# A change to a kernel

A Trainium2 kernel in raw Bass. Each change is traced through the code before it is run; then its result is given, and at the end why.

## The inputs

From the reference program:

~~~python
kernel_name = 'mk_gnn_preln_d1_gnn_r8_b2c915'
_drawn_inputs = setup_inputs
def setup_inputs(seed: int=0):
    np.random.seed(seed)
    _w = jnp.asarray
    def _rec_inputs():
        import jax
        import jax.numpy as jnp
        _gk = jax.random.key(seed)
        x = -0.000202 + 1 * jax.random.normal(jax.random.fold_in(_gk, 1), (6250, 128), jnp.float32)
        src = jax.random.randint(jax.random.fold_in(_gk, 2), (100000,), 0, 6250, jnp.int32)
        dst = jax.random.randint(jax.random.fold_in(_gk, 3), (100000,), 0, 6250, jnp.int32)
        _o = jnp.argsort(dst, stable=True)
        src = src[_o]
        dst = dst[_o]
        edge_attr_128 = 9.41057e-06 + 1 * jax.random.normal(jax.random.fold_in(_gk, 11), (100000, 128), jnp.float32)
        return (x, src, dst, edge_attr_128)
    x, src, dst, edge_attr_128 = _rec_inputs()
    def _L0_gnn_setup():
        import jax, jax.numpy as jnp
        import numpy as np
        ALPHA = 0.2
        N_NODES = 6250
        N_EDGES = 200000
        IN_F = 128
        OUT_F = 128
        key = jax.random.key(seed)
        k1, k2, k3, k4, k5 = jax.random.split(key, 5)
        x = jax.random.normal(k1, (N_NODES, IN_F), dtype=jnp.float32)
        edge = jax.random.randint(k2, (2, N_EDGES), 0, N_NODES, dtype=jnp.int64)
        edge_embed = jax.random.normal(k3, (N_EDGES, OUT_F), dtype=jnp.float32)
        a = jax.random.normal(k4, (OUT_F, IN_F + OUT_F), dtype=jnp.float32) * (1.414 * np.sqrt(2.0 / (OUT_F + IN_F + OUT_F)))
        a_2 = jax.random.normal(k5, (1, OUT_F), dtype=jnp.float32) * (1.414 * np.sqrt(2.0 / (1 + OUT_F)))
        return {'x': x, 'edge': edge, 'edge_embed': edge_embed, 'a': a, 'a_2': a_2}
    _L0_gnn_all = _L0_gnn_setup()
    _L0_gnn_in = {k: v for k, v in _L0_gnn_all.items() if k in ('a', 'a_2')}
    del _L0_gnn_all
    return {'x': x, 'src': src, 'dst': dst, 'edge_attr_128': edge_attr_128, 'L0_gnn_a': _L0_gnn_in['a'], 'L0_gnn_a_2': _L0_gnn_in['a_2']}
def setup_inputs(seed=0):
    import zlib
    import numpy as np
    out = dict(_drawn_inputs(seed))
    spreads = {}
    factors = {}
    for name, (base, spread) in spreads.items():
        noise = np.random.default_rng([zlib.crc32(name.encode()), seed]).standard_normal(out[name].shape)
        drawn = base * np.exp(spread * noise) if base else spread * noise
        out[name] = jnp.asarray(drawn.astype(out[name].dtype))
    for name, factor in factors.items():
        out[name] = (out[name] * factor).astype(out[name].dtype)
    return out
~~~

## The kernel

This version passes the check below. Parts that the changes do not touch are left out, as marked.

~~~python
from contextlib import ExitStack
import numpy as np
import concourse.bass as bass
from concourse import mybir
ALU = mybir.AluOpType
ACT = mybir.ActivationFunctionType
F32 = mybir.dt.float32
BF16 = mybir.dt.bfloat16
I16 = mybir.dt.int16
I32 = mybir.dt.int32
U32 = mybir.dt.uint32
AX_X = mybir.AxisListType.X
ENGINE = mybir.EngineType
P = 128
NODES, EDGES, FEAT = 6250, 100000, 128
EPS = 1e-5
SLOPE = 0.2
TINY = 1e-12
WINDOWS = -(-NODES // P)
BUCKETS = WINDOWS + 1
LAST_ROWS = NODES - (WINDOWS - 1) * P
COLS = EDGES // P
TAIL = EDGES - COLS * P
GT = 8
RG = 7
RT = GT * RG
ROUNDS = -(-(COLS + 1) // RT)
TILES = ROUNDS * RT
GROUPS = ROUNDS * RG
LAST_FULL = COLS - (GROUPS - 1) * GT
CHUNKS = [7, 14, 34, 26, 12, 5]
assert sum(CHUNKS) == GROUPS and RT >= BUCKETS - 1
FIRST_GROUP = [sum(CHUNKS[:c]) for c in range(len(CHUNKS))]
END_GROUP = [sum(CHUNKS[:c + 1]) for c in range(len(CHUNKS))]
NSTEPS = [n + RG for n in CHUNKS]
FIRST_STEP = [sum(NSTEPS[:c]) for c in range(len(CHUNKS))]
STEPS = sum(NSTEPS)
UNITS = STEPS // RG
MAXT = max(CHUNKS) * GT
FULL = len(CHUNKS) - 2
STEP_MASK = (1 << 18) - GT * P
assert STEPS * GT * P <= STEP_MASK and STEPS % RG == 0
SLOTS = 2 * RG
ROW = FEAT + 4
PROB, PLACE = FEAT, FEAT + 1
SPAN = 9
RING = 56
ROWS = 64
SHIFT = 14
EXACT = 1 << 23
NW = 3
FIN_UNITS = -(-WINDOWS // NW)
ADD_LAG = 2
BACKS = RG
PER_BANK = 3
X_PART = 12
LAST_TILES = COLS + 1 - (GROUPS - 1) * GT
NO_CHECK = "the table's entries are clamped on chip"
FETCH = 5
AHEAD = 3
LEAD = RG - 2
PLACE_BUFS = 4
BLOCKS = -(-TILES // P)
PLAN = [
    ("stats",), ("hots", 0), ("dots", 0, 12), ("count", 0), ("dots", 12, 17), ("base", 0), ("dots", 17, WINDOWS), ("nodes",),
    ("feed", 0, 1), ("feed", 1, 5, "hots", 1), ("base", 1), ("feed", 6, 1), ("feed", 7, 6, "self"), ("table", 0),
    ("feed", 13, 7, "hots", 2), ("base", 2), ("feed", 20, 1), ("pairs", 0, 0, 14, 21, 4), ("feed", 29, 4), ("table", 1),
    ("pairs", 1, 0, 21, 33, 4), ("feed", 45, 2), ("feed", 47, 7, "hots", 3), ("base", 3), ("feed", 54, 1), ("table", 2), ("feed", 55, 11),
    ("pairs", 2, 0, 28, 66, 3), ("feed", 78, 2, "hots", 4), ("base", 4), ("feed", 80, 1), ("table", 3),
    ("pairs", 2, 28, 35, 81, 3), ("pairs", 2, 35, 41, 84, 2), ("feed", 86, 2), ("table", 4), ("feed", 88, 3, "hots", 5), ("base", 5),
    ("feed", 91, 1), ("table", 5), ("pairs", 3, 0, 14, 92, 1), ("pairs", 3, 14, 28, 94, 2), ("pairs", 3, 28, 33, 98, 0),
    ("pairs", 4, 0, 19, 98, 0), ("pairs", 5, 0, 12, 98, 0),
]
def ring_slot(g):
    return (g + SHIFT) % RING
def chunk_of(g):
    return max(c for c in range(len(CHUNKS)) if FIRST_GROUP[c] <= g)
def reads_before(g):
    n = 1
    for what, *at in PLAN:
        if what == "feed" and at[2:3] == ["hots"]:
            n += sum(at[0] + j < g for j in range(at[1]))
    return n
def parts_to(c):
    return sum(next((at[1] for what, *at in PLAN if what == "feed" and at[2:] == ["hots", d]), 1) for d in range(c))
def run_feeds(engine, g0, n, feed_group):
    hi = g0 + n - 1
    assert not any(g0 < g <= hi for g in FIRST_GROUP)
    if g0 < RG:
        for g in range(g0, hi):
            feed_group(g, chunk_of(g0))
    elif n > 2:
        with engine.Fori(g0, hi) as g:
            feed_group(g, chunk_of(g0))
    elif n == 2:
        feed_group(g0, chunk_of(g0))
    feed_group(hi, chunk_of(hi + 1))
def share(total, part, parts):
    return range(total * part // parts, total * (part + 1) // parts)
def stretches(c, s0, s1, g0, per):
    whole = (s1 - s0) // RG
    cuts = {0, whole}
    for r in range(whole):
        a, b = s0 + RG * r, s0 + RG * (r + 1)
        ends = b + FETCH > NSTEPS[c] or (c == 0 and a == 0) or c >= FULL
        if ends or any(per and g0 + per * r < g <= g0 + per * (r + 1) for g in [*FIRST_GROUP, GROUPS]):
            cuts |= {r, r + 1}
    cuts = sorted(cuts)
    return list(zip(cuts, cuts[1:])), whole
def run_pairs(engine, c, s0, s1, g0, per, step):
    after = {(j + 1) * RG // per - 1: j for j in range(per)}
    runs, whole = stretches(c, s0, s1, g0, per)
    for lo, hi in runs:
        def body(r):
            for j in range(RG):
                at = FIRST_STEP[c] + s0 + j
                which = s0 + RG * r + j, at % RG, r + at // RG, j < RG - 1
                if j in after:
                    step(c, *which, g0 + per * r + after[j], chunk_of(g0 + per * lo + after[j] + 1))
                else:
                    step(c, *which, None, None)
        if hi - lo == 1:
            body(lo)
        else:
            with engine.Fori(lo, hi) as r:
                body(r)
    left = s1 - s0 - RG * whole
    if left:
        after = {(j + 1) * left // per - 1: j for j in range(per)} if whole == 0 else {}
        for j in range(left):
            at = FIRST_STEP[c] + s0 + RG * whole + j
            which = s0 + RG * whole + j, at % RG, at // RG, j < left - 1
            g = g0 + after[j] if j in after else None
            step(c, *which, g, None if g is None else chunk_of(g + 1))
def dve_hots(c):
    return 6 if c >= FULL else 4
def hot_buffer(k):
    return 2 if k == RG - 1 else k % 2
def gnn_kernel(nc, x, src, edge_attr, a, a_2, out):
    ctx = ExitStack()
    with ctx:
        def sb(name, shape, dt):
            return ctx.enter_context(nc.sbuf_tensor(name, shape, dt))
        def sem(name):
            return ctx.enter_context(nc.semaphore(name))
        ordered = nc.dram_tensor("ordered_rows", [STEPS * GT * P, ROW], F32, kind="Internal").ap()
        self_part = nc.dram_tensor("self_part", [P, WINDOWS * ROW], F32, kind="Internal").ap()
        places = nc.dram_tensor("places", [TILES, P], BF16, kind="Internal").ap()
        feed = sb("feed", [P, SLOTS * GT * ROW], F32)
        back = sb("back", [P, BACKS * GT * ROW], F32)
        acc = sb("acc", [P, (BUCKETS + SPAN - 1) * ROW], F32)
        table = sb("table", [65, STEPS * GT], I32)
        hots = sb("hots", [P, 3 * GT, P], F32)
        place_rows = sb("place_rows", [P, PLACE_BUFS, GT * P], BF16)
# ... lines 155 to 158 left out
        bucket = sb("bucket", [P, TILES], BF16)
        dest = sb("dest", [P, SLOTS * GT], I32)
        junk = sb("junk", [P, GT, P], BF16)
        chosen = sb("chosen", [P, GT, BUCKETS + 1], F32)
# ... lines 163 to 209 left out
        FIN_SLOTS = -(-2 * WINDOWS * FEAT // (GT * BUCKETS))
        LAST_OVER = max(g for g in range(GROUPS) if ring_slot(g) < FIN_SLOTS)
# ... lines 212 to 216 left out
        placeT = hots[:, 20:24, :].bitcast(BF16).rearrange("p c f -> p (c f)")[:, 0:BLOCKS * P]
        stats = feed[:, (SLOTS * GT - 3) * ROW:(SLOTS * GT - 3) * ROW + 6 * WINDOWS]
        psum = ctx.enter_context(nc.psum_tensor("psum", [P, 8 * 512], F32))
        psum_sets = psum[:, 0:6 * 512].rearrange("p (s b f) -> p s b f", s=2, b=3)
        SCORES = 6
        SPARE, FIRST_TILE = 400, 504
        PIECE = 13 * GT
        CONSTS, EDGE_W, NUMBERS, LANES, ZERO = 7, 0, FEAT, 192, 192 + P
        assert FEAT + BUCKETS <= LANES
        assert SPARE >= GT * BUCKETS and SPARE + PIECE <= FIRST_TILE and SPARE + 2 * BUCKETS <= FIRST_TILE and MAXT // GT < ROWS
        def pair_pieces(c):
            npairs = NSTEPS[c] * GT
            return [(lo, min(npairs, lo + PIECE)) for lo in range(0, npairs, PIECE)]
        def pieces_to(c):
            return sum(len(pair_pieces(d)) for d in range(c))
        def bank(b, lo, n, rows=P):
            return psum[0:rows, b * 512 + lo:b * 512 + lo + n]
        names = """a_loaded src_loaded pool_set released landed fed vec hots_made totals_done totals_read rows_known sums_done tiles_done bases_done rank_ready rank_picked rank_summed row_bits dest_done
            place16_done first_done started_done pairs_done table_done place_made placeT_done placeT_copied place_stored
            weights_step weights_copied consts_done stats_done mean_done var_done std_done
            self_done self_copied self_saved parts_done acc_zero
            edge_dots place_hot_done chosen_done extra_set piece_read zed_done node_scores leaky_done prob_done tagged
            dve_hot apart_done act_hot step_done rest_cleared relu_done dots_done first_rows selfT_done selfT_copied self_scaled pool_added rest_zero acc_done inv_done scaledT_done scaledT_copied
            out_ready self_added result_done final_loaded kept_done stored""".split()
        (a_loaded, src_loaded, pool_set, released, landed, fed, vec, hots_made, totals_done, totals_read, rows_known, sums_done, tiles_done, bases_done, rank_ready, rank_picked, rank_summed, row_bits, dest_done,
         place16_done, first_done, started_done, pairs_done, table_done, place_made, placeT_done, placeT_copied, place_stored,
         weights_step, weights_copied, consts_done, stats_done, mean_done, var_done, std_done,
         self_done, self_copied, self_saved, parts_done, acc_zero,
         edge_dots, place_hot_done, chosen_done, extra_set, piece_read, zed_done, node_scores, leaky_done, prob_done, tagged,
         dve_hot, apart_done, act_hot, step_done, rest_cleared, relu_done, dots_done, first_rows, selfT_done, selfT_copied, self_scaled, pool_added, rest_zero, acc_done, inv_done, scaledT_done, scaledT_copied,
         out_ready, self_added, result_done, final_loaded, kept_done, stored) = (sem(n) for n in names)
        x_sem = [sem(f"x{n}") for n in range((WINDOWS - 1) // X_PART + 1)]
        load_sem = [sem(f"load{k}") for k in range(RG)]
        place_sem = [sem(f"place{k}") for k in range(RG)]
        filled = [sem(f"filled{c}") for c in range(len(CHUNKS))]
        scattered = [sem(f"scattered{k}") for k in range(RG)]
        back_sem = [sem(f"back{k}") for k in range(RG)]
        feed_g = feed[:, :].rearrange("p (g r) -> p g r", r=GT * ROW)
        back_g = back[:, :].rearrange("p (g r) -> p g r", r=GT * ROW)
        edge_cols = edge_attr[0:COLS * P, :].rearrange("(p t) f -> p t f", t=COLS)
        ordered_g = ordered.rearrange("(g p u) r -> g p (u r)", p=P, u=GT)
        acc_w = acc[:, :].rearrange("p (w r) -> p w r", r=ROW)
        node_terms = back[:, 0:WINDOWS * FEAT // 2].bitcast(BF16).rearrange("p (w f) -> p w f", f=FEAT)
        fin_x = ring[:, 0:2 * WINDOWS * FEAT].bitcast(F32).rearrange("p (w f) -> p w f", f=FEAT)
        own_rows = feed[:, 0:WINDOWS * FEAT].rearrange("p (w f) -> p w f", f=FEAT)
        assert WINDOWS * FEAT <= RG * GT * ROW and ROUNDS % 2 == 0
        last_T = hots[:, 0:2 * NW, :].rearrange("p (s k) f -> p s k f", s=2)
        def x_windows(dst):
            whole = x[0:(WINDOWS - 1) * P, :].rearrange("(w p) f -> p w f", p=P)
            parts = [(dst[:, w:w + X_PART, 0:FEAT], whole[:, w:w + X_PART, :]) for w in range(0, WINDOWS - 1, X_PART)]
            return parts + [(dst[0:LAST_ROWS, WINDOWS - 1, 0:FEAT], x[(WINDOWS - 1) * P:NODES, :])]
        PRODUCT, ADD = 32, 64
        LAST_WIN, LAST_OUT = (BUCKETS - 1) * ROW, 5 * 512 + (PER_BANK - 1) * (FEAT + 1)
        def load_values(engine, S, what, n, most):
            _, vals = nc.values_load_multi_w_load_instructions(
                table[what:what + 1, bass.ds(S * GT, n)], engines=[engine],
                min_val=0, max_val=most, skip_runtime_bounds_check_because=NO_CHECK)
            return [nc.s_assert_within(v, 0, most, skip_runtime_bounds_check_because=NO_CHECK) for v in vals]
        LAST = len(CHUNKS) - 1
        FINAL_LOADS = (WINDOWS - 1) // X_PART + 1 + 1
        FULL_STEP = FIRST_STEP[FULL]
        def aparts(c, S):
            return (S - FIRST_STEP[c]) * (GT - dve_hots(c)) + sum(NSTEPS[d] * (GT - dve_hots(d)) for d in range(c))
        def scatters(k, c):
            return GT * -(-(END_GROUP[c] - k) // RG) - (GT - LAST_TILES if c == LAST and k == RG - 1 else 0)
        def row_tags(slot):
            return feed_g[:, bass.ds(slot, 1), :].rearrange("p g (u r) -> p (g u) r", r=ROW)
        FILL_AHEAD, HEAD_FILLS = 8, 2
        fill_chunk = [max(c for c in range(len(CHUNKS)) if FIRST_STEP[c] <= RG * u) for u in range(UNITS)]
        fill_at = {(0, 3): 2, (0, 5): 3, (0, 6): 4, (1, 1): 5, (1, 3): 6, (1, 5): 7, (2, 0): 8, (2, 2): 9, (2, 4): 10}
        assert fill_chunk[HEAD_FILLS] == 1 and list(fill_at.values()) == list(range(HEAD_FILLS, 3 + FILL_AHEAD))
        for u in range(3 + FILL_AHEAD, UNITS):
            assert RG * (u - FILL_AHEAD) <= FIRST_GROUP[fill_chunk[u]] and u - FILL_AHEAD < ROUNDS - 2
        block = ctx.enter_context(nc.Block())
        @block.sync
        def _(sp):
            def load(g, slot, k):
                sp.dma_start(row_tags(slot)[:, :, 0:FEAT], edge_cols[:, bass.ds(g * GT, GT), :])\
                  .then_inc(load_sem[k], 16)
            def load_places(g, k):
                rows = places[bass.ds(g * GT, GT), :].rearrange("(a t) p -> a (t p)", a=1)
                sp.dma_start(place_rows[:, bass.ds(g % PLACE_BUFS, 1), :].rearrange("p a n -> p (a n)"),
                             rows.to_broadcast([P, GT * P])).then_inc(place_sem[k], 16)
            sp.dma_start(src_row[:, 0:COLS], src[0:COLS * P].rearrange("(p t) -> p t", t=COLS)).then_inc(src_loaded, 16)
            sp.wait_ge(pool_set, 1)
            sp.dma_start(src_row[0:TAIL, COLS:COLS + 1],
                         src[COLS * P:EDGES].rearrange("(p t) -> p t", t=1)).then_inc(src_loaded, 16)
            for n, (dst, part) in enumerate(x_windows(acc_w)):
                if dst.shape[0] < P:
                    sp.wait_ge(pool_set, 3)
                sp.dma_start(dst, part).then_inc(x_sem[n], 16)
            def fill(r, c):
                sp.dma_start(ordered_g[bass.ds(r * RG, RG), :, :].rearrange("g p r -> p g r"),
                             empty[:, :, :].to_broadcast([P, RG, GT * ROW])).then_inc(filled[c], 16)
            load(0, 0, 0)
# ... lines 312 to 315 left out
            def announce(r, k):
                sp.wait_ge(load_sem[k], 16 * (r + 1))
                sp.wait_ge(place_sem[k], 16 * (r + 1))
                sp.sem_inc(landed, 1)
            def next_places(r, k):
                sp.wait_ge(place_hot_done, r * RG + k + AHEAD - PLACE_BUFS + 1)
                load_places(r * RG + k + AHEAD, (k + AHEAD) % RG)
            announce(0, 0)
            load_places(AHEAD, AHEAD)
            announce(0, 1)
            for k in range(2, RG):
                load(k, k, k)
            load(RG, RG, 0)
            for g in range(1, RG + LEAD):
                if g + 1 < RG + LEAD:
                    announce((g + 1) // RG, (g + 1) % RG)
                next_places(g // RG, g % RG)
                if g < RG:
                    load(RG + g, RG + g, g)
            def pass_ahead(r, k):
                r, k = r + (k + LEAD) // RG, (k + LEAD) % RG
                announce(r, k)
                if not isinstance(r, int) or r * RG + k + AHEAD < GROUPS:
                    next_places(r, k)
            def later_round(r):
                for k in range(RG):
                    if not isinstance(r, int):
                        if k == 0:
                            fill(r + FILL_AHEAD, c)
                    elif (r, k) in fill_at:
                        fill(fill_at[r, k], fill_chunk[fill_at[r, k]])
                    elif k == 0 and 3 <= r < UNITS - FILL_AHEAD:
                        fill(r + FILL_AHEAD, fill_chunk[r + FILL_AHEAD])
                    sp.wait_ge(scattered[k], 16 * GT * r)
                    load((r + 1) * RG + k, ((r + 1) % 2) * RG + k, k)
                    pass_ahead(r, k)
            for r in range(1, 3):
                later_round(r)
            for c in [*range(1, len(CHUNKS)), None]:
                rounds = [r for r in range(3, ROUNDS - 2) if (fill_chunk + [None] * FILL_AHEAD)[r + FILL_AHEAD] == c]
                if len(rounds) < 3 or c is None:
                    for r in rounds:
                        later_round(r)
                else:
                    with sp.Fori(rounds[0], rounds[-1] + 1) as r:
                        later_round(r)
            sp.wait_ge(leaky_done, LAST_OVER + 1)
            sp.wait_ge(dest_done, LAST_OVER + 1)
            for dst, part in x_windows(fin_x):
                sp.dma_start(dst, part).then_inc(final_loaded, 16)
            own = self_part.rearrange("p (w r) -> p w r", r=ROW)
            r = ROUNDS - 2
            for k in range(RG):
                sp.wait_ge(scattered[k], 16 * GT * r)
                slot = ((r + 1) % 2) * RG + k
                if k < RG - 1:
                    load((r + 1) * RG + k, slot, k)
                else:
                    last = feed_g[:, slot, :].rearrange("p (u r) -> p u r", r=ROW)
                    sp.dma_start(last[:, 0:LAST_FULL, 0:FEAT],
                                 edge_cols[:, COLS - LAST_FULL:COLS, :]).then_inc(load_sem[k], 16)
                    sp.wait_ge(load_sem[k], 16 * (r + 2))
                    sp.dma_start(last[0:TAIL, LAST_FULL, 0:FEAT], edge_attr[COLS * P:EDGES, :]).then_inc(load_sem[k], 16)
                    sp.wait_ge(load_sem[k], 16 * (r + 3))
                pass_ahead(r, k)
            for k in range(LEAD, RG):
                announce(ROUNDS - 1, k)
            def start_chunk(c):
                for k in range(RG):
                    sp.wait_ge(scattered[k], 16 * scatters(k, c))
                for S in range(FIRST_STEP[c], FIRST_STEP[c] + FETCH):
                    k = S % RG
                    sp.wait_ge(step_done, S - RG + 1)
                    sp.dma_start(back_g[:, k:k + 1, :], ordered_g[bass.ds(S, 1), :, :].rearrange("g p r -> p g r")).then_inc(back_sem[k], 16)
            start_chunk(LAST - 1)
            sp.wait_ge(self_saved, 16)
            sp.dma_start(own_rows, own[:, :, 0:FEAT]).then_inc(final_loaded, 16)
            start_chunk(LAST)
            out_w = out[0:(WINDOWS - 1) * P, :].rearrange("(w p) f -> p w f", p=P)
            for i in range(WINDOWS // RG):
                sp.wait_ge(result_done, RG * (i + 1))
                n = RG if i < WINDOWS // RG - 1 else RG - 1
                sp.dma_start(out_w[:, RG * i:RG * i + n, :], fin_x[:, RG * i:RG * i + n, :]).then_inc(stored, 16)
            sp.dma_start(out[(WINDOWS - 1) * P:NODES, :], fin_x[0:LAST_ROWS, WINDOWS - 1, :]).then_inc(stored, 16)
            sp.wait_ge(stored, 16 * (WINDOWS // RG + 1))
        @block.gpsimd
        def _(pool):
            pool.memset(src_row[:, COLS:TILES], WINDOWS * P).then_inc(pool_set, 1)
            pool.memset(acc_w[:, :, FEAT:ROW], 0.0).then_inc(pool_set, 1)
            pool.memset(acc_w[:, WINDOWS - 1, 0:FEAT], 0.0).then_inc(pool_set, 1)
# ... lines 406 to 432 left out
            pool.iota(psum_set[:, (MAXT + RT) // (2 * GT) * 2 * GT:], [[3 * 512, (GT + (MAXT + RT) % (2 * GT)) // GT], [0, GT]],
                      base=0, channel_multiplier=0, allow_small_or_imprecise_dtypes=True).then_inc(pool_set, 1)
            tags = feed[:, :].rearrange("p (n r) -> p n r", r=ROW)
            pool.memset(tags[:, :, FEAT:ROW], 0.0).then_inc(pool_set, 1)
            pool.iota(lanes[:, :], [[1, P]], base=0, channel_multiplier=0,
# ... lines 438 to 444 left out
            pool.affine_select(out=earlier[:, :], in_=earlier[:, :], compare_op=ALU.is_gt, fill=0.0, base=0,
                               pattern=[[1, ROWS]], channel_multiplier=-1).then_inc(extra_set, 1)
            pool.wait_ge(extra_set, 5)
            pool.affine_select(out=pick[:, :], in_=pick[:, :], compare_op=ALU.not_equal, fill=1.0, base=1 - ROWS,
                               pattern=[[0, ROWS]], channel_multiplier=1).then_inc(extra_set, 1)
            def scatter_round(r, parity):
                for k in range(RG):
                    slot = parity * RG + k
                    first = isinstance(r, int) and r == 0 and k == 0
                    if not first:
                        pool.wait_ge(fed, r * RG + k + 1)
                    if not isinstance(r, int) or r > 0:
                        pool.wait_ge(scattered[k], r * (16 * GT))
                    if isinstance(r, int) and r * RG + k in FIRST_GROUP:
                        of = FIRST_GROUP.index(r * RG + k)
                        pool.wait_ge(filled[of], 16 * fill_chunk.count(of))
                    pool.sem_inc(released, 1)
                    for u in range(LAST_TILES if isinstance(r, int) and r == ROUNDS - 1 and k == RG - 1 else GT):
                        n = slot * GT + u
                        if first and u < GT - 1:
                            pool.wait_ge(first_rows, u + 1)
                        elif first:
                            pool.wait_ge(fed, 1)
                        pool.indirect_dma_start(
                            out=ordered, out_offset=bass.IndirectOffsetOnAxis(ap=dest[:, n:n + 1], axis=0),
                            in_=feed[:, n * ROW:(n + 1) * ROW], in_offset=None,
                        ).then_inc(scattered[k], 16)
            r = 0
            while r < ROUNDS:
                run = 0
                while r + run < ROUNDS - 1 and not any(RG * (r + run) <= g < RG * (r + run + 1) for g in FIRST_GROUP):
                    run += 1
                if r % 2 == 0 and run >= 4:
                    with pool.Fori(r // 2, (r + run) // 2) as i:
                        scatter_round(2 * i, 0)
                        scatter_round(2 * i + 1, 1)
                    r += run // 2 * 2
                else:
                    scatter_round(r, r % 2)
                    r += 1
            pool.wait_ge(final_loaded, 16 * FINAL_LOADS)
            for n in range(1, FIN_UNITS, 2):
                at = slice(NW * n, NW * n + NW)
                pool.wait_ge(self_scaled, n // 2 * NW + NW)
                pool.tensor_tensor(fin_x[:, at, :], fin_x[:, at, :], own_rows[:, at, :], ALU.add).then_inc(pool_added, 1)
        @block.scalar
        def _(act):
# ... lines 492 to 515 left out
            def fill(r):
                act.dma_start(ordered_g[r * RG:(r + 1) * RG, :, :].rearrange("g p r -> p g r"),
                              empty[:, :, :].to_broadcast([P, RG, GT * ROW])).then_inc(filled[fill_chunk[r]], 16)
            for r in range(HEAD_FILLS):
                fill(r)
            def node_relu():
                act.wait_ge(var_done, 1)
                act.activation(rstd[:, :], moments[:, :, 1], ACT.Sqrt, bias=eps_col[:, :]).then_inc(std_done, 1)
                for w in range(WINDOWS):
                    act.activation(acc[:, w * ROW:w * ROW + FEAT], acc[:, w * ROW:w * ROW + FEAT], ACT.Relu,
                                   bias=moments[:, w, 0:1]).then_inc(relu_done, 1)
            def windows_of(n):
                return slice(NW * n, min(WINDOWS, NW * n + NW))
            def save(n):
                at = windows_of(n)
                act.wait_ge(self_done, n + 1)
                act.copy(acc_w[:, at, 0:FEAT], bank(2 + n % 2, 0, (at.stop - at.start) * P).rearrange("p (k f) -> p k f", f=P))\
                   .then_inc(self_copied, 1)
# ... lines 534 to 548 left out
            def scale_rows(g):
                tags = row_tags(g % SLOTS)
                act.wait_ge(leaky_done, g + 1)
                act.activation(tags[:, :, PROB], leaky[:, bass.ds(g % 2, 1), :].rearrange("p a t -> p (a t)"),
                               ACT.Exp, scale=-1.0).then_inc(prob_done, 1)
                act.activation(tags[:, :, PLACE], place16[:, bass.ds(g * GT, GT)], ACT.Copy).then_inc(tagged, 1)
                act.wait_ge(dest_done, g + 1)
                act.wait_ge(prob_done, g + 1)
                for u in range(GT):
                    emb = tags[:, u, 0:FEAT]
                    last = act.activation(emb, emb, ACT.Copy, scale=tags[:, u, PROB:PROB + 1])
                    if isinstance(g, int) and g == 0 and u < GT - 1:
                        last.then_inc(first_rows, 1)
                last.then_inc(fed, 1)
            def feed_group(g, c):
                if not isinstance(g, int) or g > 0:
                    scale_rows(g - 1)
                if isinstance(g, int) and g == GROUPS - 1:
                    scale_rows(g)
                if isinstance(g, int) and (0, g) in fill_at:
                    fill(fill_at[0, g])
            def read_back(S, k):
                act.dma_start(back_g[:, k:k + 1, :],
                              ordered_g[bass.ds(S, 1), :, :].rearrange("g p r -> p g r")).then_inc(back_sem[k], 16)
            def start_chunk(c):
                if 0 < c < LAST - 1:
                    act.wait_ge(step_done, FIRST_STEP[c] - RG + FETCH)
                for q in range(RG):
                    act.wait_ge(scattered[q], 16 * scatters(q, c))
                if c < LAST - 1:
                    for S in range(FIRST_STEP[c], FIRST_STEP[c] + FETCH):
                        read_back(S, S % RG)
            def step(c, s, k, turn):
                S = FIRST_STEP[c] + s
                if not isinstance(S, int) or S >= 2:
                    act.wait_ge(step_done, S - 1)
                if not isinstance(s, int) or s + FETCH < NSTEPS[c]:
                    read_back(S + FETCH, (k + FETCH) % RG)
                act.wait_ge(back_sem[k], 16 * (turn + 1))
                if isinstance(S, int) and S == 0:
                    act.wait_ge(self_saved, 16)
                if not isinstance(S, int) or S > 0:
                    act.wait_ge(act_hot, S)
                tags = back_g[:, k, :].rearrange("p (u r) -> p u r", r=ROW)
# ... lines 593 to 605 left out
            def paired(c, s, k, turn, more, g, of):
                step(c, s, k, turn)
                if g is not None:
                    feed_group(g, of)
            for what, *at in PLAN:
                if what == "stats":
                    node_relu()
                elif what == "feed" and len(at) > 2:
                    for j in range(at[1]):
                        feed_group(at[0] + j, None)
                        for n in share(FIN_UNITS, j, at[1]) if at[2] == "self" else ():
                            self_unit(n)
                elif what == "feed":
                    run_feeds(act, *at[:2], feed_group)
                elif what == "pairs":
                    if at[1] == 0:
                        start_chunk(at[0])
# ... lines 623 to 635 left out
        def _(pe):
# ... lines 637 to 651 left out
            def hots_of(g, u, n):
                return hots_ring[:, bass.ds(ring_slot(g), 1), u * BUCKETS:(u + n) * BUCKETS]
            def totals(c, part, parts, g=None):
                if g is not None:
                    pe.wait_ge(rank_picked, g + 1)
                todo = share(CHUNKS[c], part, parts)
                for n in todo:
                    pe.wait_ge(hots_made, FIRST_GROUP[c] + n + 1)
                    last = pe.matmul(bank(SCORES, 0, GT * BUCKETS, ROWS), slide[:, ROWS - n:2 * ROWS - n],
                                     hots_of(FIRST_GROUP[c] + n, 0, GT).rearrange("p a n -> p (a n)"),
                                     start=n == todo[0], stop=n == todo[-1])
                last.then_inc(totals_done, 1)
            def base_sums(c):
                pe.wait_ge(rows_known, parts_to(c + 1))
                if c == 0:
                    pe.wait_ge(extra_set, 6)
                n = CHUNKS[c]
                pe.matmul(bank(SCORES, SPARE, BUCKETS, n), earlier[0:n, 0:n], group_rows[0:n, :], start=True, stop=True)
                pe.matmul(bank(SCORES, SPARE + BUCKETS, BUCKETS, n), every[0:n, 0:n], group_rows[0:n, :], start=True, stop=True)                  .then_inc(sums_done, 1)
            def block_ranks(g, c):
                if isinstance(g, int) and g == FIRST_GROUP[c]:
                    pe.wait_ge(bases_done, c + 1)
                if not isinstance(g, int) or g > 0:
                    pe.wait_ge(chosen_done, g)
                group = pick[:, bass.ds(g - FIRST_GROUP[c], 1)].to_broadcast([ROWS, P])
                for part in range(2):
                    pe.matmul(bank(SCORES, 0, GT * BUCKETS), group,
# ... lines 679 to 685 left out
            def table_sums(c):
                pe.wait_ge(bases_done, c + 1)
                pe.matmul(bank(SCORES, FIRST_TILE, 1, BUCKETS), tiles_before[0:1, c % 2, :], ident[0:1, 0:1], start=True, stop=True)\
                  .then_inc(first_done, 1)
                pe.wait_ge(started_done, c + 1)
                for n, (lo, hi) in enumerate(pair_pieces(c)):
                    if n > 0:
                        pe.wait_ge(piece_read, pieces_to(c) + n)
                    pe.matmul(bank(SCORES, SPARE, hi - lo, 65), ones_bf[0:BUCKETS, 0:65], started[:, lo:hi],
                              start=True, stop=True).then_inc(pairs_done, 1)
            def self_product(n):
                pe.wait_ge(selfT_copied, n + 1)
                if n >= 2:
                    pe.wait_ge(self_copied, n - 1)
                for k in range(min(WINDOWS, NW * n + NW) - NW * n):
                    last = pe.matmul(bank(2 + n % 2, k * P, P), last_T[:, n % 2, k, :], A1w[:, :], start=True, stop=True)
                last.then_inc(self_done, 1)
            def self_unit(n):
                if n == 0:
                    pe.wait_ge(relu_done, WINDOWS)
                if n >= 2:
                    pe.wait_ge(selfT_copied, n - 1)
                for k, w in enumerate(range(NW * n, min(WINDOWS, NW * n + NW))):
                    last = pe.transpose(bank(n % 2, k * P, P), acc_w[:, w, 0:FEAT], ident[:, :])
                last.then_inc(selfT_done, 1)
                if n > 0:
                    self_product(n - 1)
                if n == FIN_UNITS - 1:
                    self_product(n)
            def look_up(g):
                pe.wait_ge(place_hot_done, g + 1)
                pe.wait_ge(rank_picked, g + 1)
                if isinstance(g, int):
                    pe.wait_ge(totals_read, reads_before(g))
                for u in range(GT):
                    for part in range(3):
                        last = pe.matmul(bank(SCORES, u * BUCKETS, BUCKETS), place_hot[:, u * P:(u + 1) * P],
                                         score_parts[:, part, :], start=part == 0, stop=part == 2)
                last.then_inc(node_scores, 1)
            def feed_group(g, c, sort=None):
                if not isinstance(g, int) or g < GROUPS - 1:
                    block_ranks(g + 1, c)
                    if sort is not None:
                        totals(*sort, g + 1)
                    look_up(g + 1)
            ahead = []
            def step(c, s, k, turn, more, g, of):
                S = FIRST_STEP[c] + s
                if g is not None and (not isinstance(g, int) or g < GROUPS - 1):
                    block_ranks(g + 1, of)
                outs = ahead.pop() if ahead else load_values(ENGINE.PE, S, PRODUCT, GT, LAST_OUT)
                if not isinstance(S, int) or S >= 2:
                    pe.wait_ge(acc_done, S - 1)
                if isinstance(S, int) and S == 0:
                    pe.wait_ge(rest_zero, 1)
                pe.matmul(psum_sets[:, bass.ds(S % 2, 1), 0, 0:PER_BANK * (FEAT + 1)], zeros[:, 0:P], zeros[:, :],
                          start=True, stop=False, skip_group_check=True)
                for u in range(GT):
# ... lines 744 to 759 left out
            for what, *at in PLAN:
# ... lines 761 to 780 left out
                elif what == "pairs":
                    if at[1] == 0:
                        pe.wait_ge(table_done, at[0] + 1)
                    run_pairs(pe, *at, step)
            pe.wait_ge(acc_done, STEPS)
            def last_products(n):
                pe.wait_ge(scaledT_copied, n + 1)
                if n >= 2:
                    pe.wait_ge(result_done, NW * (n - 1))
                for k in range(min(WINDOWS, NW * n + NW) - NW * n):
                    last = pe.matmul(bank(2 + n % 2, k * P, P), last_T[:, n % 2, k, :], A2T[:, :], start=True, stop=True)
                last.then_inc(out_ready, 1)
# ... lines 793 to 802 left out
        def _(dve):
            made = [0]
            def done(ins):
                made[0] += 1
                ins.then_inc(vec, 1)
                dve.wait_ge(vec, made[0])
# ... lines 809 to 814 left out
            def make_hots(g, n):
                shape = [P, n * GT, BUCKETS]
                dve.tensor_tensor(hots_ring[:, ring_slot(g):ring_slot(g) + n, :].rearrange("p g (t w) -> p (g t) w", w=BUCKETS),
                                  bank(CONSTS, NUMBERS, BUCKETS).rearrange("p (a w) -> p a w", a=1).to_broadcast(shape),
                                  bucket[:, g * GT:(g + n) * GT].rearrange("p (t a) -> p t a", a=1).to_broadcast(shape),
                                  ALU.is_equal).then_inc(hots_made, n)
            def add_totals(c, part):
                n = parts_to(c) + part + 1
                dve.wait_ge(totals_done, n)
                rows = group_rows if part == 0 else more_rows
                dve.tensor_reduce(rows[:, :], bank(SCORES, 0, GT * BUCKETS, ROWS).rearrange("p (u b) -> p b u", u=GT),
                                  axis=AX_X, op=ALU.add).then_inc(totals_read, 1)
                dve.wait_ge(totals_read, n)
                if part == 0:
                    dve.sem_inc(rows_known, 1)
                else:
                    dve.tensor_tensor(group_rows[:, :], group_rows[:, :], more_rows[:, :], ALU.add).then_inc(rows_known, 1)
# ... lines 832 to 849 left out
            def table_chunk(c):
# ... lines 851 to 859 left out
                for n, (lo, hi) in enumerate(pair_pieces(c)):
                    dve.wait_ge(pairs_done, pieces_to(c) + n + 1)
                    dve.tensor_scalar(win[:, lo:hi], bank(SCORES, SPARE, hi - lo, 65), -1.0, None, ALU.add).then_inc(piece_read, 1)
                dve.wait_ge(piece_read, pieces_to(c + 1))
                s0 = FIRST_STEP[c]
# ... lines 865 to 868 left out
                done(dve.tensor_tensor(passed, steps, steps[:, :, 0:1].to_broadcast([65, npairs // GT, GT]), ALU.subtract))
                dve.tensor_scalar(adds[:, :, 0], steps[ADD:ADD + 1, :, 0], row, None, ALU.mult).then_inc(vec, 1)
                dve.tensor_scalar(adds[:, :, 1], passed[ADD:ADD + 1, :, GT - 1], row, None, ALU.mult).then_inc(vec, 1)
                dve.tensor_scalar(wrap, since, float(PER_BANK), float(512 - PER_BANK * wide), ALU.is_ge, ALU.mult)\
                   .then_inc(vec, 1)
# ... lines 874 to 883 left out
            def node_stats():
# ... lines 885 to 900 left out
                dve.scalar_tensor_tensor(out=var, in0=var, scalar=1.0 / FEAT, in1=half_gap, op0=ALU.mult,
                                         op1=ALU.add).then_inc(var_done, 1)
            def node_dots(lo, hi):
                dve.wait_ge(weights_copied, 4)
                for w in range(lo, hi):
                    dve.wait_ge(relu_done, w + 1)
                    dve.scalar_tensor_tensor(out=node_terms[:, w, :], in0=acc[:, w * ROW:w * ROW + FEAT], scalar=1.0,
                                             in1=node_w[:, :], op0=ALU.mult, op1=ALU.mult,
                                             accum_out=score[:, w:w + 1]).then_inc(dots_done, 1)
            def nodes():
                dve.wait_ge(std_done, 1)
                done(dve.reciprocal(rstd[:, :], rstd[:, :]))
                dve.wait_ge(dots_done, WINDOWS)
                full, rest = score[:, :], score_rest[:, 0:WINDOWS]
                done(dve.tensor_tensor(full, full, rstd[:, :], ALU.mult))
                done(dve.tensor_copy(score_parts[:, 0, 0:WINDOWS], full))
                done(dve.tensor_tensor(rest, full, score_parts[:, 0, 0:WINDOWS], ALU.subtract))
                done(dve.tensor_copy(score_parts[:, 1, 0:WINDOWS], rest))
                done(dve.tensor_tensor(rest, rest, score_parts[:, 1, 0:WINDOWS], ALU.subtract))
                dve.tensor_copy(score_parts[:, 2, 0:WINDOWS], rest).then_inc(parts_done, 1)
# ... lines 921 to 939 left out
            def start_places(g):
                dve.wait_ge(landed, g + 1)
                dve.tensor_scalar(place_hot[:, :], place_rows[:, bass.ds(g % PLACE_BUFS, 1), :].rearrange("p a n -> p (a n)"),
                                  lane[:, :], None, ALU.is_equal).then_inc(place_hot_done, 1)
            def pick_ranks(g):
                dve.wait_ge(rank_ready, g + 1)
                dve.tensor_tensor(row_parts[:, :, :], bank(SCORES, 0, GT * BUCKETS).rearrange("p (t w) -> p t w", w=BUCKETS),
                                  hots_ring[:, bass.ds(ring_slot(g), 1), :].rearrange("p a (t w) -> p (a t) w", w=BUCKETS),
                                  ALU.mult).then_inc(rank_picked, 1)
            def edge_dot(g, u):
                dve.scalar_tensor_tensor(out=junk[:, u, :],
                                         in0=feed[:, bass.ds(((g % SLOTS) * GT + u) * ROW, FEAT)],
                                         scalar=1.0, in1=bank(CONSTS, EDGE_W, FEAT), op0=ALU.mult, op1=ALU.mult,
                                         accum_out=chosen[:, u, BUCKETS:BUCKETS + 1]).then_inc(edge_dots, 1)
            def start_group(g, todo=(), c=None, part=None):
                start_places(g)
                for u in range(GT):
                    if u == GT // 2:
                        for h in todo:
                            make_hots(h, 1)
                        pick_ranks(g)
                    edge_dot(g, u)
                    rank_rows(g, u)
                    if todo and u == GT - 2:
                        add_totals(c, part)
# ... lines 965 to 982 left out
            def feed_group(g, c):
                end_group(g)
                if not isinstance(g, int) or g < GROUPS - 1:
                    start_group(g + 1)
            def feed_and_make(g0, n, c):
                for j in range(n):
                    todo = [FIRST_GROUP[c] + i for i in share(CHUNKS[c], j, n)]
                    end_group(g0 + j)
                    start_group(g0 + j + 1, todo, c, j)
# ... lines 992 to 996 left out
                def wait():
                    dve.wait_ge(step_done, S + 1)
                    if not isinstance(S, int) or S > 0:
                        dve.wait_ge(acc_done, S)
# ... lines 1001 to 1012 left out
            def add_back(S):
                if isinstance(S, int) and S >= FULL_STEP:
                    add_step(S, load_values(ENGINE.DVE, S, ADD, 1, LAST_WIN)[0], None)
                else:
                    add_step(S, *load_values(ENGINE.DVE, S, ADD, 2, LAST_WIN))
            def step(c, s, k, turn, more, g, of):
                S = FIRST_STEP[c] + s
# ... lines 1020 to 1066 left out
            for S in range(STEPS - ADD_LAG, STEPS):
                add_back(S)
            dve.wait_ge(acc_done, STEPS)
            total = acc_w[:, 0:WINDOWS, PROB]
            done(dve.tensor_scalar(denom[:, :], total, 0.0, TINY, ALU.is_equal, ALU.mult))
# ... lines 1072 to 1078 left out
            def add_self(n):
                for w in range(NW * n, min(WINDOWS, NW * n + NW)):
                    dve.scalar_tensor_tensor(out=fin_x[:, w, :], in0=own_rows[:, w, :], scalar=kept[:, w:w + 1],
                                             in1=fin_x[:, w, :], op0=ALU.mult, op1=ALU.add).then_inc(self_added, 1)
            def result(n):
                dve.wait_ge(out_ready, n + 1)
                for k, w in enumerate(range(NW * n, min(WINDOWS, NW * n + NW))):
                    if n % 2:
                        dve.wait_ge(pool_added, n // 2 + 1)
                    else:
                        dve.wait_ge(self_added, w - NW * (n // 2) + 1)
                    dve.scalar_tensor_tensor(out=fin_x[:, w, :], in0=bank(2 + n % 2, k * P, P), scalar=inv[:, w:w + 1],
                                             in1=fin_x[:, w, :], op0=ALU.mult, op1=ALU.add).then_inc(result_done, 1)
# ... lines 1092 to 1097 left out
_INS = [("x", F32), ("src", I32), ("edge_attr_128", F32), ("L0_gnn_a", F32), ("L0_gnn_a_2", F32)]
def kernel(x, src, dst, edge_attr_128, L0_gnn_a, L0_gnn_a_2):
# ... lines 1100 to 1104 left out
    for name, dt in _INS:
        arr = np.ascontiguousarray(given[name])
        arrays[f"in_{name}"] = arr
        args.append(nc.dram_tensor(f"in_{name}", arr.shape, dt, kind="ExternalInput").ap())
    args.append(nc.dram_tensor("out_0", (NODES, FEAT), F32, kind="ExternalOutput").ap())
# ... lines 1110 to 1113 left out
~~~

## The check

Each version is built for the chip and then run in the instruction-level simulator with its race detector on. The run must end, and the outputs must be finite and agree with the reference within bounds. A version can fail by a data race, a semaphore race, a deadlock, NaN or inf, wrong values, a read of memory that it has not written, or a refusal by the build. The simulator fills memory that was never written with NaN and refuses most reads of bytes that still belong to an earlier tile. The race detector takes semaphore waits and drains, with what follows from them, as order. Queue order serves between TensorE's matmuls and transposes, except in the row-tile case below; on another engine it does not order a compute instruction's write after an earlier compute instruction's read, whatever the distance. It also counts as data races, when nothing orders them, two engines on one PSUM bank and 32-partition quadrant, reads included; two matmuls from different row tiles of one tiling mode into one bank and quadrant; and two Pool instructions in which different Q7 cores both read or both write the same 16 partitions, the cores being counted from each operand's start partition. A wait on an engine's compute instruction covers its earlier compute instructions. Most reads of SBUF or PSUM bytes last written under another tensor's name are refused, padding included.

## Change 1, to the kernel above

~~~diff
--- before.py
+++ after.py
@@ -61,6 +61,8 @@
 LEAD = RG - 2
 PLACE_BUFS = 4
 BLOCKS = -(-TILES // P)
+ROW_TILES = {66: 57, 75: 66, 84: 75, 93: None}
+ROW_U, BATCH = GT - 1, 8
 PLAN = [
     ("stats",), ("hots", 0), ("dots", 0, 12), ("count", 0), ("dots", 12, 17), ("base", 0), ("dots", 17, WINDOWS), ("nodes",),
     ("feed", 0, 1), ("feed", 1, 5, "hots", 1), ("base", 1), ("feed", 6, 1), ("feed", 7, 6, "self"), ("table", 0),
@@ -248,6 +250,8 @@
         x_sem = [sem(f"x{n}") for n in range((WINDOWS - 1) // X_PART + 1)]
         load_sem = [sem(f"load{k}") for k in range(RG)]
         place_sem = [sem(f"place{k}") for k in range(RG)]
+        row_dest = sem("row_dest")
+        row_sem = {g: sem(f"rows{g}") for g in ROW_TILES}
         filled = [sem(f"filled{c}") for c in range(len(CHUNKS))]
         scattered = [sem(f"scattered{k}") for k in range(RG)]
         back_sem = [sem(f"back{k}") for k in range(RG)]
@@ -278,7 +282,9 @@
         def aparts(c, S):
             return (S - FIRST_STEP[c]) * (GT - dve_hots(c)) + sum(NSTEPS[d] * (GT - dve_hots(d)) for d in range(c))
         def scatters(k, c):
-            return GT * -(-(END_GROUP[c] - k) // RG) - (GT - LAST_TILES if c == LAST and k == RG - 1 else 0)
+            return scatters_in(k, -(-(END_GROUP[c] - k) // RG)) - (GT - LAST_TILES if c == LAST and k == RG - 1 else 0)
+        def scatters_in(k, rounds):
+            return GT * rounds - sum(g % RG == k and g // RG < rounds for g in ROW_TILES)
         def row_tags(slot):
             return feed_g[:, bass.ds(slot, 1), :].rearrange("p g (u r) -> p (g u) r", r=ROW)
         FILL_AHEAD, HEAD_FILLS = 8, 2
@@ -332,6 +338,31 @@
                 next_places(g // RG, g % RG)
                 if g < RG:
                     load(RG + g, RG + g, g)
+            def fetch_places(g):
+                sp.wait_ge(fed, g + 1)
+                at = (g % SLOTS) * GT + ROW_U
+                sp.dma_start(table[0:1, 0:P], dest[:, at:at + 1]).then_inc(row_dest, 16)
+                sp.wait_ge(row_dest, 16 * (list(ROW_TILES).index(g) + 1))
+            def rows_out(g, lo, hi):
+                at = ((g % SLOTS) * GT + ROW_U) * ROW
+                for b in range(lo, hi):
+                    _, rows = nc.values_load_multi_w_load_instructions(
+                        table[0:1, b * BATCH:(b + 1) * BATCH], engines=[ENGINE.SP],
+                        min_val=0, max_val=STEPS * GT * P - 1, skip_runtime_bounds_check_because=NO_CHECK)
+                    for j, row in enumerate(rows):
+                        p = b * BATCH + j
+                        row = nc.s_assert_within(row, 0, STEPS * GT * P - 1, skip_runtime_bounds_check_because=NO_CHECK)
+                        sp.dma_start(ordered[bass.ds(row, 1), :], feed[p:p + 1, at:at + ROW]).then_inc(row_sem[g], 16)
+            def some_rows(i):
+                for g, first in ROW_TILES.items():
+                    if first is not None and i == first:
+                        fetch_places(g)
+                    elif first is not None and first < i <= first + 8:
+                        batches = share(P // BATCH, i - first - 1, 8)
+                        rows_out(g, batches.start, batches.stop)
+            def slot_free(g):
+                if g - SLOTS in ROW_TILES:
+                    sp.wait_ge(row_sem[g - SLOTS], 16 * P)
             def pass_ahead(r, k):
                 r, k = r + (k + LEAD) // RG, (k + LEAD) % RG
                 announce(r, k)
@@ -346,19 +377,17 @@
                         fill(fill_at[r, k], fill_chunk[fill_at[r, k]])
                     elif k == 0 and 3 <= r < UNITS - FILL_AHEAD:
                         fill(r + FILL_AHEAD, fill_chunk[r + FILL_AHEAD])
-                    sp.wait_ge(scattered[k], 16 * GT * r)
+                    sp.wait_ge(scattered[k], 16 * scatters_in(k, r))
+                    slot_free((r + 1) * RG + k)
                     load((r + 1) * RG + k, ((r + 1) % 2) * RG + k, k)
                     pass_ahead(r, k)
+                    some_rows((r - 1) * RG + k)
             for r in range(1, 3):
                 later_round(r)
             for c in [*range(1, len(CHUNKS)), None]:
                 rounds = [r for r in range(3, ROUNDS - 2) if (fill_chunk + [None] * FILL_AHEAD)[r + FILL_AHEAD] == c]
-                if len(rounds) < 3 or c is None:
-                    for r in rounds:
-                        later_round(r)
-                else:
-                    with sp.Fori(rounds[0], rounds[-1] + 1) as r:
-                        later_round(r)
+                for r in rounds:
+                    later_round(r)
             sp.wait_ge(leaky_done, LAST_OVER + 1)
             sp.wait_ge(dest_done, LAST_OVER + 1)
             for dst, part in x_windows(fin_x):
@@ -366,8 +395,9 @@
             own = self_part.rearrange("p (w r) -> p w r", r=ROW)
             r = ROUNDS - 2
             for k in range(RG):
-                sp.wait_ge(scattered[k], 16 * GT * r)
+                sp.wait_ge(scattered[k], 16 * scatters_in(k, r))
                 slot = ((r + 1) % 2) * RG + k
+                slot_free((r + 1) * RG + k)
                 if k < RG - 1:
                     load((r + 1) * RG + k, slot, k)
                 else:
@@ -378,15 +408,21 @@
                     sp.dma_start(last[0:TAIL, LAST_FULL, 0:FEAT], edge_attr[COLS * P:EDGES, :]).then_inc(load_sem[k], 16)
                     sp.wait_ge(load_sem[k], 16 * (r + 3))
                 pass_ahead(r, k)
+                some_rows((r - 1) * RG + k)
             for k in range(LEAD, RG):
                 announce(ROUNDS - 1, k)
             def start_chunk(c):
                 for k in range(RG):
                     sp.wait_ge(scattered[k], 16 * scatters(k, c))
+                for g in ROW_TILES:
+                    if FIRST_GROUP[c] <= g < END_GROUP[c]:
+                        sp.wait_ge(row_sem[g], 16 * P)
                 for S in range(FIRST_STEP[c], FIRST_STEP[c] + FETCH):
                     k = S % RG
                     sp.wait_ge(step_done, S - RG + 1)
                     sp.dma_start(back_g[:, k:k + 1, :], ordered_g[bass.ds(S, 1), :, :].rearrange("g p r -> p g r")).then_inc(back_sem[k], 16)
+            fetch_places(93)
+            rows_out(93, 0, P // BATCH)
             start_chunk(LAST - 1)
             sp.wait_ge(self_saved, 16)
             sp.dma_start(own_rows, own[:, :, 0:FEAT]).then_inc(final_loaded, 16)
@@ -454,12 +490,14 @@
                     if not first:
                         pool.wait_ge(fed, r * RG + k + 1)
                     if not isinstance(r, int) or r > 0:
-                        pool.wait_ge(scattered[k], r * (16 * GT))
+                        pool.wait_ge(scattered[k], 16 * scatters_in(k, r))
                     if isinstance(r, int) and r * RG + k in FIRST_GROUP:
                         of = FIRST_GROUP.index(r * RG + k)
                         pool.wait_ge(filled[of], 16 * fill_chunk.count(of))
                     pool.sem_inc(released, 1)
                     for u in range(LAST_TILES if isinstance(r, int) and r == ROUNDS - 1 and k == RG - 1 else GT):
+                        if u == ROW_U and isinstance(r, int) and r * RG + k in ROW_TILES:
+                            continue
                         n = slot * GT + u
                         if first and u < GT - 1:
                             pool.wait_ge(first_rows, u + 1)
@@ -474,7 +512,7 @@
                 run = 0
                 while r + run < ROUNDS - 1 and not any(RG * (r + run) <= g < RG * (r + run + 1) for g in FIRST_GROUP):
                     run += 1
-                if r % 2 == 0 and run >= 4:
+                if r % 2 == 0 and run >= 4 and not any(RG * r <= g < RG * (r + run) for g in ROW_TILES):
                     with pool.Fori(r // 2, (r + run) // 2) as i:
                         scatter_round(2 * i, 0)
                         scatter_round(2 * i + 1, 1)
@@ -575,6 +613,9 @@
                     act.wait_ge(step_done, FIRST_STEP[c] - RG + FETCH)
                 for q in range(RG):
                     act.wait_ge(scattered[q], 16 * scatters(q, c))
+                for g in ROW_TILES:
+                    if FIRST_GROUP[c] <= g < END_GROUP[c]:
+                        act.wait_ge(row_sem[g], 16 * P)
                 if c < LAST - 1:
                     for S in range(FIRST_STEP[c], FIRST_STEP[c] + FETCH):
                         read_back(S, S % RG)
~~~

### Trace

1. The diff, in order.
- Constants: `ROW_TILES = {66: 57, 75: 66, 84: 75, 93: None}`, `ROW_U` = 7, `BATCH` = 8.
- Semaphores `row_dest` and four `row_sem`.
- `scatters` is rebuilt on `scatters_in`, which subtracts one per row tile of the lane.
- SP helpers: `fetch_places` (DMA from `dest` to `table[0:1, 0:P]`), `rows_out` (register loads, then one-row DMAs from `feed` to `ordered`), `some_rows`, `slot_free`.
- `later_round`: new `scattered` value, `slot_free`, `some_rows`; the SP `Fori` becomes unrolled rounds.
- Round 12 gets the same treatment. `start_chunk` on SP waits `row_sem`. Group 93 is fetched and written after the rounds.
- Pool: new `scattered` values, tile 7 skipped in the four groups, a condition on its `Fori`.
- ACT `start_chunk` waits `row_sem`.

2. Constants. COLS = 781, ROUNDS = 14, GROUPS = 98, LAST_TILES = 6. FIRST_GROUP = 0, 7, 21, 55, 81, 93; NSTEPS = 14, 21, 41, 33, 19, 12; FIRST_STEP = 0, 14, 35, 76, 109, 128; STEPS = 140, UNITS = 20. Row tiles by (round, lane): 66 = (9, 3), 75 = (10, 5), 84 = (12, 0), 93 = (13, 2). Semaphores: 73 names, 39 in lists, 5 new, 117 in all, against the 256 on the core, of which some are reserved.

3. Does `scattered` still add up? Lane 3: Pool adds 8 DMAs per round, 7 in round 9. `scatters_in(3, 10)` = 80 - 1 = 79. `scatters(3, 3)`: (81-3)/7 rounds up to 12, 96 - 1 = 95, including group 80. `scatters(2, 4)`: 13 rounds, and 93//7 = 13 is not below 13, so 104. `scatters(6, 5)`: 112 - 2 = 110. All match the increments.

4. Could `g // RG < rounds` receive a symbolic round? On SP every round is now an int. On Pool, a run starting at round 2 has length 1, at 4 length 3 (group 55 is in round 7), at 8 length 3 (group 81 is in round 11), at 12 length 1. No run reaches 4, so no Pool `Fori` exists. The unrolled SP rounds 3 to 11 take the branch `3 <= r < UNITS - FILL_AHEAD` (12) and issue fills 11 to 19 with the same chunks as before.

5. Do the indices of `some_rows` cover every batch? i = (r-1)*7+k. Group 66: fetch at i = 57, batches 0-1 at 58, 14-15 at 65. Group 75: fetch at 66, batches at 67 to 74. Group 84: fetch at 75 (r = 11, k = 5), batches at 76 to 83, and i = 83 is the last of round 12. Sixteen batches of 8 give 128 rows and 2048 on each `row_sem`.

6. Deadlock at a fetch? At i = 57 SP waits `fed` 67, having announced groups through i + 12 = 69 and loaded through 71. At 66: `fed` 76, announced 78. At 75: `fed` 85, announced 87, and Pool's wait for `filled[4]` at group 81 is met by fills issued in rounds 8 to 10. Group 93 is fetched after all 98 are announced. No cycle appears in the printed lines.

7. Reuse of `feed` and `dest`. `slot_free(i + 14)` looks at group i: at i = 66 all rows of 66 were issued by 65, and at 75 those of 75 by 74. Group 80's announcement follows, so later ACT and DVE writes to that slot sit behind `landed`. `own_rows` covers 6272 columns, slots 0 to 5, including group 84's slot 0; its DMA follows `start_chunk(LAST - 1)`, which waits `row_sem[84]`. Slot 9 of group 93 is outside it.

8. Who writes the bytes fetched? `fed` at g+1 follows ACT's `dest_done` wait and its tag and row writes, so both source buffers are ordered. The fetch writes `table` row 0, columns 0 to 127; the other printed loads name rows 32 and 64. The three refetches follow SP's register loads, whose values have already addressed issued DMAs. The [128,1] to [1,128] copy has equal element counts; no printed line shows a shape test.

9. The destination `ordered` is first filled from `empty`, and a scattered row must land after that fill. Pool closes this with `pool.wait_ge(filled[of], 16 * fill_chunk.count(of))` at each first group. `rows_out` moves some rows to SP, and no SP line waits on `filled`. Is there a transitive path? For 66 and 75 (chunk 3), yes: at i = 55 SP waits `scattered[6]` through round 7, which holds group 55, issued by Pool after its `filled[3]` wait.

10. Group 84, chunk 4. At i = 76 SP's `scattered` waits reach group 76, short of 81. The printed lines show no wait on `released`, so this case stays open.

11. Group 93, chunk 5. `fill_chunk`: unit 19 (steps 133 to 139) starts at 133 ≥ 128 and counts in `filled[5]`, issued by SP in round 11, k = 0. Chunk 5 owns steps 128 to 139, so 7 of its 12 steps lie in that fill. Pool waits `filled[5]` only at group 93, after `pool.wait_ge(fed, 94)`. SP's `fetch_places(93)` waits exactly `fed` 94, on which Pool's wait depends; so it cannot imply that wait. DVE cannot have required the 94th `released` for dest of 93 either: Pool increments it after `fed` 94, which itself needs `dest_done` 94. SP's `scattered` waits stop at group 83. `row_dest` covers only the fetch. `place_hot_done` and `landed` concern earlier work.

12. Could SP's own queue order the two writes? Both fill and rows are SP DMAs. The Trainium skill states that two DMAs on the same engine and queue are not ordered, and that only the full completion semaphore says the data has landed. SP issues the rows of 93 without waiting `filled[5]`. The 128 destinations of that tile, sorted by source edge order over a chunk spanning 12 steps, practically always touch steps 133 and up.

13. Remaining places: ACT's `start_chunk` waits `row_sem` for chunks 3, 4 and 5, and SP's for chunks 4 and 5, so read-back follows the rows. The row DMAs are DRAM writes from SBUF, legal on SP.

14. Weighing: slots, counts and progress close. The write to `ordered` from `rows_out(93, ...)` is unordered with the fill of unit 19, on every schedule; group 84 may add another. The fill finishes early in time, so values would probably be right, but the detector goes by waits. The forecast is a data race in DRAM, with a refusal of the transposing fetch as the lesser possibility.

Verdict before the run: it fails with a data race (chance of passing: 22 in 100).

### Result

The version passed the check. It also gave the right result on a Trainium2 chip.

## Why change 1 passed

A near version deadlocked:

~~~text
DeadlockException: Deadlock detected!
simulate(): machine quiescent with 6 timeline(s) still parked — deadlock:
  Core 0: SP waits for an instruction of its own.
  The program has branches, so an instruction said to be still to come may never run.
  Core 0: SP is stuck at I-540 (DMACopy, kernel.py:300): rows23 (Sem193) is 512 and must be >= 2048. SP I-567 (DMACopy, kernel.py:355) would add 16, but comes 5 instructions after this wait, on the same engine; 95 more instructions would add to it.
[cut]
~~~

From that version to this one:

~~~diff
--- before.py
+++ after.py
@@ -62,5 +62,5 @@
 PLACE_BUFS = 4
 BLOCKS = -(-TILES // P)
-ROW_TILES = {23: 18, 37: 32, 55: 50, 69: 64, 86: 77, 93: None}
+ROW_TILES = {66: 57, 75: 66, 84: 75, 93: None}
 ROW_U, BATCH = GT - 1, 8
 PLAN = [
@@ -358,6 +358,6 @@
                     if first is not None and i == first:
                         fetch_places(g)
-                    elif first is not None and first < i <= first + 13:
-                        batches = share(P // BATCH, i - first - 1, 13)
+                    elif first is not None and first < i <= first + 8:
+                        batches = share(P // BATCH, i - first - 1, 8)
                         rows_out(g, batches.start, batches.stop)
             def slot_free(g):
@@ -422,12 +422,9 @@
                     sp.wait_ge(step_done, S - RG + 1)
                     sp.dma_start(back_g[:, k:k + 1, :], ordered_g[bass.ds(S, 1), :, :].rearrange("g p r -> p g r")).then_inc(back_sem[k], 16)
-            done = share(P // BATCH, (ROUNDS - 2) * RG - 1 - ROW_TILES[86], 13)
-            rows_out(86, done.start, P // BATCH)
             fetch_places(93)
-            rows_out(93, 0, 9)
+            rows_out(93, 0, P // BATCH)
             start_chunk(LAST - 1)
             sp.wait_ge(self_saved, 16)
             sp.dma_start(own_rows, own[:, :, 0:FEAT]).then_inc(final_loaded, 16)
-            rows_out(93, 9, P // BATCH)
             start_chunk(LAST)
             out_w = out[0:(WINDOWS - 1) * P, :].rearrange("(w p) f -> p w f", p=P)
~~~

The easiest place to break is `slot_free`. At i = (r-1)*7+k SP loads group i + 14 into group i's slot, so `sp.wait_ge(row_sem[g - SLOTS], 16 * P)` runs at i = g - SLOTS, the row group's own number, before `some_rows(i)`. SP itself issues those rows, so all must be issued by the trip before. Here `first < i <= first + 8` ends at 65 and 74 for groups 66 and 75. For group 84, whose slot takes no further edge load, it ends at 83, the last call of `some_rows`.

In the near version `23: 18` with 13 trips runs to i = 31, past the load of group 37 at i = 23. By then trips 19 to 22 had issued `share(16, j, 13)` for j = 0 to 3: 4 batches, 32 rows, 512. The message says exactly that: `rows23` 512, needs 2048, and 1 + 95 missing increments, all SP's own. The rule is in the code.

The fill is ordered too. SP issues unit 19 before group 84's load in round 11, and `announce(12, 0)` waits for that load. On the chip, the DMA page makes the semaphore write land after every earlier write of that SDMA engine, across queues; fill and load both have 128 partitions outermost, so likely k = 16 for each.

The trace in hindsight. Step 12's "SP issues the rows of 93 without waiting `filled[5]`" is true, since no direct wait exists. The conclusion in step 14, "unordered with the fill of unit 19, on every schedule", is false. Step 11 looked for an indirect wait and dismissed the one that exists with "`place_hot_done` and `landed` concern earlier work"; `landed` follows `sp.wait_ge(load_sem[k], 16 * (r + 1))`, on loads issued after the fill. Step 11's "`row_dest` covers only the fetch" is too narrow in the same way: `fetch_places(93)` also waits for the full count of a DMA that SP issues after the fill.

Step 12 also took the unordered-DMA rule alone. It forbids relying on queue order, but the same page orders the semaphore write behind earlier writes on each SDMA engine, which suffices when the later DMA uses all of them.

Step 10's open case closes likewise: unit 18 is issued in round 10 before group 77's load, announced at i = 65, while the rows of 84 start at i = 76. So the passing version has neither suspected race. Steps 5 and 7 had the decisive counts right, though without naming the deadlock they avert.

To carry over. When one queue both issues DMAs in pieces and waits for them before reusing their slot, count that the last piece is issued before that wait. Before calling an earlier DMA on that queue unordered, look for a full-count wait on a later DMA there that uses all 16 engines.
